# A change to a kernel

A Trainium2 kernel in Tile for eight cores. Each change is traced through the code before it is run; then its result is given, and at the end why.

## The inputs

From the reference program:

~~~python
kernel_name = 'mk_vit_tower_cls_d1_tok_img1024_r4_543267'
~~~

The reference program's inputs, by name, type and shape, before any split over the cores:

~~~text
x: bfloat16 [32, 3, 96, 96]
cls_tok: bfloat16 [1, 1, 256]
L0_tok_cls_token: bfloat16 [1, 1, 256]
L0_tok_cls_pos_embedding: bfloat16 [1, 1, 256]
L0_tok_ln1_g: bfloat16 [768]
L0_tok_ln1_b: bfloat16 [768]
L0_tok_W: bfloat16 [768, 256]
L0_tok_bias: bfloat16 [256]
L0_tok_ln2_g: bfloat16 [256]
L0_tok_ln2_b: bfloat16 [256]
L0_attn_W: bfloat16 [768, 256]
L0_attn_b: bfloat16 [768]
L0_ffn_centroids: bfloat16 [8, 256]
L0_ffn_ln_g: bfloat16 [8, 256]
L0_ffn_ln_b: bfloat16 [8, 256]
L0_ffn_w1: bfloat16 [8, 1024, 256]
L0_ffn_b1: bfloat16 [8, 1024]
L0_ffn_w2: bfloat16 [8, 256, 1024]
L0_ffn_b2: bfloat16 [8, 256]
~~~

## The kernel

This version passes the check below.

~~~python
import numpy as np
import ml_dtypes
from concourse import mybir
import concourse.bass as bass
BF = mybir.dt.bfloat16
F32 = mybir.dt.float32
FR = mybir.dt.float32r
F16 = mybir.dt.float16
OP = mybir.AluOpType
ACTF = mybir.ActivationFunctionType
AX = mybir.AxisListType
G8 = [list(range(8))]
CORES = ("core_a", "core_b", "hbm")
EPS = 1e-5
CAP = 48
NB = CAP // 16
T = 38
def input_shard_spec():
    return {
        "x": (CORES, None, None, None),
        "L0_ffn_ln_g": (CORES, None),
        "L0_ffn_ln_b": (CORES, None),
        "L0_ffn_w1": (CORES, None, None),
        "L0_ffn_b1": (CORES, None),
        "L0_ffn_w2": (CORES, None, None),
    }
def _consts():
    pos = np.arange(36)
    hy, wx = pos // 6, pos % 6
    omega = (1.0 / np.float32(10000.0) ** (np.arange(64, dtype=np.float32) / np.float32(63))).astype(np.float32)
    xx = wx[:, None].astype(np.float32) * omega[None]
    yy = hy[:, None].astype(np.float32) * omega[None]
    pe36 = np.concatenate([np.sin(xx), np.cos(xx), np.sin(yy), np.cos(yy)], 1)
    pe = np.zeros((128, 256), np.float32)
    t_of = np.arange(128) % 64
    i_of = np.arange(128) // 64
    valid = t_of < T
    for i in range(2):
        pe[64 * i + 2:64 * i + 38] = pe36
    nd = np.zeros((2, 128), np.float32)
    for b in range(2):
        nd[b] = valid & ((t_of >= 2) | ((b == 0) & (i_of == 0)))
    dup = lambda b, p: t_of[p] < 2 and not (b == 0 and i_of[p] == 0)
    L = np.zeros((3, 128, 128), np.float32)
    for li, (bs, bd) in enumerate(((0, 0), (0, 1), (1, 1))):
        for p in range(128):
            if not valid[p]:
                continue
            if dup(bd, p):
                if t_of[p] == 1 and bs == 0:
                    L[li, 0, p] = 1.0
                continue
            for q in range(128):
                if nd[bs, q] and (bs < bd or q < p):
                    L[li, q, p] = 1.0
    mask = np.zeros((128, T), np.float32)
    maskt = np.zeros((128, T), np.float32)
    delta = np.zeros((128, T), np.float32)
    s_of = np.arange(T)
    for p in range(128):
        t = t_of[p]
        if t < T:
            mask[p] = np.where(s_of > t, -1e30, 0.0)
            maskt[p] = np.where(t > s_of, -1e30, 0.0)
            delta[p, t] = 1.0
    bones = (i_of[:, None] == i_of[None, :]).astype(np.float32)
    ind = np.zeros((128, 384), np.float32)
    patch = (t_of >= 2) & valid
    ind[0, 128:256] = patch
    ind[1, 256:384] = patch
    ind[2, 256:384] = t_of == 0
    ind[3, 256:384] = t_of == 1
    ind[4, 256:384] = t_of == 1
    pe_hi = pe.astype(ml_dtypes.bfloat16).astype(np.float32)
    pe_lo = pe - pe_hi
    row0 = np.zeros((128, 256), np.float32)
    row0[0, 0:128] = 1.0
    row0[0, 128:256] = ~valid
    e256 = np.tile(256.0 * np.arange(8), (128, 1))
    cb = np.concatenate([ind, pe_hi, pe_lo, row0, mask, maskt, delta, bones, L[0], L[1], L[2], nd[0][:, None], nd[1][:, None], e256], 1)
    kmask = np.zeros((128, 4), np.float32)
    for p in range(128):
        kmask[p, (p % 64) // 16] = 1.0
    cf = np.concatenate([kmask, (nd.T - 1.0) * 1e4, np.tile(np.arange(8.0), (128, 1)), np.eye(128)], 1)
    io = np.tile((256 * np.arange(8)[:, None] + np.arange(CAP)[None]).reshape(-1), (128, 1))
    return cb.astype(ml_dtypes.bfloat16), cf.astype(np.float32), io.astype(np.float16)
def kernel(tc, ins, outs):
    nc = tc.nc
    ET = mybir.EngineType
    with tc.sbuf_pool(name="sb", bufs=1) as pool, tc.psum_pool(name="ps", bufs=8) as pp:
        with tc.manual_schedule(engines={ET.PE, ET.DVE, ET.Activation}):
            _body(tc, nc, ins, outs, pool, pp)
def _body(tc, nc, ins, outs, pool, pp):
    ins = {k: v[(slice(None),) * len(v.shape)] for k, v in ins.items()}
    out = outs[0][:, :, :]
    cb_np, cf_np, io_np = _consts()
    cb_d = nc.inline_tensor(cb_np, name="cbf")
    cf_d = nc.inline_tensor(cf_np, name="cf32")
    io_d = nc.inline_tensor(io_np, name="cio")
    V, S, P, PE, Y = nc.vector, nc.scalar, nc.gpsimd, nc.tensor, nc.sync
    R2 = range(2)
    def sb(shape, dt, name):
        return pool.tile(shape, dt, name=name)
    def ps1(shape, dt, name):
        return pp.tile(shape, dt, name=name, tag="g")
    xt = sb([72, 16, 96], BF, "xt")
    xw = sb([72, 6, 16, 16], BF, "xw")
    idb = sb([128, 128], BF, "idb")
    W = sb([128, 2, 3, 256], BF, "W")
    NCB = cb_np.shape[1]
    cb = sb([128, NCB], BF, "cb")
    cf = sb([128, cf_np.shape[1]], F32, "cf")
    io = sb([128, 8 * CAP], F16, "io")
    wq = sb([128, 6, 256], BF, "wq")
    w1 = sb([128, 8, 256], BF, "w1")
    w2 = sb([128, 2, 1024], BF, "w2")
    gb1 = sb([128, 2, 2, 3], BF, "gb1")
    vec = sb([5, 256], BF, "vec")
    b2t = sb([8, 256], BF, "b2t")
    tbias = sb([1, 256], BF, "tbias")
    rows = sb([128, 768], BF, "rows")
    cen = sb([8, 256], BF, "cen")
    fgb = sb([128, 2, 2], BF, "fgb")
    fb1 = sb([128, 8], BF, "fb1")
    zb = sb([128, 512], BF, "zb")
    onesr = sb([128, 128], FR, "onesr")
    xT = sb([128, 6, 4, 64], FR, "xT")
    xsq = sb([128, 6, 4, 64], FR, "xsq")
    gW = sb([128, 6, 258], FR, "gW")
    V.memset(zb[:], 0.0)
    P.memset(idb[:], 0.0)
    P.affine_select(out=idb[:], in_=idb[:], compare_op=OP.not_equal, fill=1.0, base=0, pattern=[[-1, 128]], channel_multiplier=1)
    V.memset(rows[:], 0.0)
    Y.dma_start(out=xt[:], in_=ins["x"].rearrange("b c (h p) w -> (b c h) p w", p=16))
    S.dma_start(out=gb1[:, 0], in_=ins["L0_tok_ln1_g"].rearrange("(a q c) -> q a c", a=2, c=3))
    Y.dma_start(out=W[:], in_=ins["L0_tok_W"].rearrange("(a q c) d -> q a c d", a=2, c=3))
    S.dma_start(out=gb1[:, 1], in_=ins["L0_tok_ln1_b"].rearrange("(a q c) -> q a c", a=2, c=3))
    S.dma_start(out=tbias[:], in_=ins["L0_tok_bias"].unsqueeze(0))
    S.preload_act_table_set("natural_log_exp_and_others")
    Y.dma_start(out=cb[:], in_=cb_d[:, :])
    for j, (nm_, ap) in enumerate((("L0_tok_ln2_g", None), ("L0_tok_ln2_b", None), ("cls_tok", 0), ("L0_tok_cls_token", 0), ("L0_tok_cls_pos_embedding", 0))):
        P.dma_start(out=vec[j:j + 1], in_=ins[nm_].unsqueeze(0) if ap is None else ins[nm_][0])
    Y.dma_start(out=wq[:], in_=ins["L0_attn_W"].rearrange("(n p) c -> p n c", p=128))
    Y.dma_start(out=rows[0:1, 0:768], in_=ins["L0_attn_b"].unsqueeze(0))
    Y.dma_start(out=cf[:], in_=cf_d[:, :])
    Y.dma_start(out=fgb[:, 0, :], in_=ins["L0_ffn_ln_g"][0].rearrange("(n p) -> p n", p=128))
    Y.dma_start(out=fgb[:, 1, :], in_=ins["L0_ffn_ln_b"][0].rearrange("(n p) -> p n", p=128))
    Y.dma_start(out=w1[:], in_=ins["L0_ffn_w1"][0].rearrange("(n p) d -> p n d", p=128))
    Y.dma_start(out=cen[:], in_=ins["L0_ffn_centroids"])
    Y.dma_start(out=w2[:], in_=ins["L0_ffn_w2"][0].rearrange("(n p) f -> p n f", p=128))
    Y.dma_start(out=io[:], in_=io_d[:, :])
    Y.dma_start(out=fb1[:], in_=ins["L0_ffn_b1"][0].rearrange("(n p) -> p n", p=128))
    Y.dma_start(out=b2t[:], in_=ins["L0_ffn_b2"])
    o = 0
    def cut(n):
        nonlocal o
        o += n
        return cb[:, o - n:o]
    ind = cut(384)[0:5]
    peh, pel = cut(256), cut(256)
    e0 = cut(128)
    inv0 = cut(128)
    mask, maskt, delta = cut(T), cut(T), cut(T)
    bones = cut(128)
    Lm = [cut(128) for _ in range(3)]
    ndc = [cut(1), cut(1)]
    e256 = cut(8)
    kmask = cf[:, 0:4]
    ndb = cf[:, 4:6]
    e8 = cf[:, 6:14]
    idf = cf[:, 14:142]
    xTp = xT[:].rearrange("p c b t -> p (c b) t")
    xsp = xsq[:].rearrange("p c b t -> p (c b) t")
    V.memset(xTp[:, :, 0:2].bitcast(F32), 0.0)
    V.memset(xTp[:, :, 38:64].bitcast(F32), 0.0)
    V.memset(xsp[:, :, 0:2].bitcast(F32), 0.0)
    V.memset(xsp[:, :, 38:64].bitcast(F32), 0.0)
    V.memset(onesr[:].bitcast(F32), 1.0)
    V.memset(gW[:, :, 256:258].bitcast(F32), 1.0)
    epst = sb([128, 2], F32, "epst")
    onesb = sb([1, 128], BF, "onesb")
    V.memset(onesb[:], 1.0)
    V.memset(epst[:, 0:1], EPS)
    V.memset(epst[:, 1:2], EPS * EPS)
    Vt = [sb([128, 16, 17], BF, f"Vt{b}") for b in R2]
    pat = sb([128, 16, 17], BF, "pat")
    P.memset(pat[:], 0.0)
    P.memset(pat[0:1, :, 16:17], 1.0)
    for b in R2:
        P.memset(Vt[b][:, :, 16:17], 1.0)
    wi = [0]
    def warm(n, on=None, w=128):
        src = zb[:, 0:w] if on is None else on
        d = ps1([128, src.shape[1]], F32, f"warm{wi[0]}")
        wi[0] += 1
        for _ in range(n):
            PE.matmul(d[:], lhsT=zb[:, 0:128], rhs=src, start=True, stop=True)
    def bits(t):
        return t[:].bitcast(BF).rearrange("p (n two) -> p n two", two=2)[:, :, 1]
    warm(26)
    xps = [ps1([128, 3, 4, 36], F32, f"xps{a}") for a in range(2)]
    xtv = xt[:].rearrange("q p (w z) -> q w p z", w=6)
    V.tensor_copy(xw[:, 0:3], xtv[:, 0:3])
    V.tensor_copy(xw[:, 3:6], xtv[:, 3:6])
    g1f = sb([128, 6], F32, "g1f")
    S.copy(g1f[:], gb1[:, 0].rearrange("p a c -> p (a c)"))
    Wv = W[:].rearrange("p a c d -> p (a c) d")
    b1f = gb1[:, 1].rearrange("p a c -> p (a c)")
    for a in range(2):
        for w in range(6):
            PE.matmul(xps[a][:, :, :, w::6].rearrange("p c b h -> p b c h"), lhsT=xw[:, w, a * 8:a * 8 + 8].rearrange("q p z -> q (p z)"),
                      rhs=idb[0:72, 0:72], start=True, stop=True)
        if a == 0:
            warm(2)
    ccp = ps1([128, 256], F32, "ccp")
    def pe_cc(ks):
        for k in ks:
            PE.matmul(ccp[:], lhsT=b1f[:, k:k + 1].broadcast_to([128, 128]), rhs=Wv[:, k], start=(k == 0), stop=False)
    pe_cc((0, 1))
    def gwv(k):
        V.tensor_scalar(gW[:, k, 0:256], Wv[:, k], g1f[:, k:k + 1], None, OP.mult)
    def gws(k):
        S.activation(gW[:, k, 0:256], Wv[:, k], ACTF.Copy, scale=g1f[:, k:k + 1])
    def xte(k):
        V.tensor_copy(xT[:, 3 * k:3 * k + 3, :, 2:38], xps[k][:])
    def xse(k):
        S.activation(xsq[:, 3 * k:3 * k + 3, :, 2:38], xps[k][:], ACTF.Square)
    P.tensor_scalar(gW[:, 2, 0:256], Wv[:, 2], g1f[:, 2:3], None, OP.mult)
    gwv(0), gwv(1), xte(0), xte(1)
    gws(3), gws(4), gws(5)
    cbs = sb([128, 256], F32, "cbs")
    xse(0)
    xse(1)
    def rsq(dst, var, eps=None, scale=1.0, bias=0.0):
        S.activation(dst, var, ACTF.Ln, bias=epst[:, 0:1] if eps is None else eps, scale=scale)
        S.activation(dst, dst, ACTF.Exp, scale=-0.5, bias=bias)
    def each(shape, dt, name):
        return [sb(shape, dt, f"{name}{b}") for b in R2]
    F = [128, 256]
    C1 = [128, 1]
    nm, msq, var, r1, r2, ra = (each(C1, F32, n) for n in ("nm", "msq", "var", "r1", "r2", "ra"))
    epm = each(C1, F32, "epm")
    u, z, wg, h, att, h1 = (each(F, F32, n) for n in ("u", "z", "wg", "h", "att", "hh"))
    st = [[sb([128, 6], F32, f"st{s}{b}") for b in R2] for s in range(3)]
    mv = [[sb([128, 2], F32, f"mv{s}{b}") for b in R2] for s in range(2)]
    xs0 = each(F, BF, "xs0")
    xsT = each([128, 2, 128], BF, "xsT")
    q = each([128, 2, 128], BF, "q")
    k_ = each([128, 2, 128], BF, "k")
    km = each([128, 4, 2, 128], BF, "km")
    WT = sb([128, 2, 768], BF, "WT")
    wps = {}
    def pe_wt(c):
        wps[c] = ps1([128, 768], BF, f"wps{c}")
        for n in range(6):
            PE.transpose(wps[c][:, n * 128:(n + 1) * 128], wq[:, n, c * 128:(c + 1) * 128], idb[:])
    yps, xp, qp, kp, vp = {}, {}, {}, {}, {}
    qps = {}
    def xTb(t, k, b):
        return t[:, k, 2 * b:2 * b + 2].rearrange("p i t -> p (i t)")
    def pe_y(b):
        yps[b] = ps1([128, 258], F32, f"yps{b}")
        for k in range(6):
            PE.matmul(yps[b][:], lhsT=xTb(xT, k, b), rhs=gW[:, k], start=(k == 0), stop=(k == 5))
    def pe_q(b):
        qps[b] = ps1([128, 128], F32, f"qps{b}")
        for k in range(6):
            PE.matmul(qps[b][:], lhsT=xTb(xsq, k, b), rhs=onesr[:], start=(k == 0), stop=(k == 5))
    csp = ps1([128, 256], F32, "csp")
    csb = sb([128, 256], F32, "csb")
    for j, k in enumerate((0, 3, 1, 4, 2, 5)):
        PE.matmul(csp[:], lhsT=onesr[:], rhs=gW[:, k, 0:256], start=(j == 0), stop=(j == 5))
    S.activation(csb[:], csp[:], ACTF.Copy, scale=-1.0 / 768)
    pe_y(0)
    pe_q(0)
    pe_cc((2, 3, 4, 5))
    PE.matmul(ccp[:], lhsT=onesb[:], rhs=tbias[:], start=False, stop=True)
    gbp = ps1([128, 2, 256], F32, "gbp")
    PE.matmul(gbp[:, 0], lhsT=ind[:, 128:256], rhs=vec[:], start=True, stop=True)
    PE.matmul(gbp[:, 1], lhsT=ind[:, 256:384], rhs=vec[:], start=True, stop=False)
    PE.matmul(gbp[:, 1], lhsT=idb[:], rhs=peh, start=False, stop=False)
    PE.matmul(gbp[:, 1], lhsT=idb[:], rhs=pel, start=False, stop=True)
    pe_y(1)
    pe_q(1)
    mrp = ps1([1, 128], F32, "mrp")
    for k in range(6):
        PE.matmul(mrp[:], lhsT=onesr[:, 0:1], rhs=xTb(xT, k, 1), start=(k == 0), stop=(k == 5))
    csr = sb([1, 256], FR, "csr")
    mrs = sb([1, 128], FR, "mrs")
    pe_wt(0)
    drep = sb([128, T, 8], BF, "drep")
    P.tensor_copy(drep[:], delta.unsqueeze(2).broadcast_to([128, T, 8]))
    fgf = sb([128, 2], F32, "fgf")
    P.tensor_copy(fgf[:], fgb[:, 0])
    fb1f = sb([128, 8], F32, "fb1f")
    cenm = sb([8, 1], F32, "cenm")
    cens = sb([8, 256], F32, "cens")
    cenc = sb([8, 256], F32, "cenc")
    w1u = sb([128, 2, 1024], BF, "w1u")
    w1T = sb([128, 2, 1024], BF, "w1T")
    w2T = sb([128, 8, 256], BF, "w2T")
    wp1, wp2 = {}, {}
    def pe_w1(c):
        wp1[c] = ps1([128, 1024], BF, f"w1p{c}")
        for n in range(8):
            PE.transpose(wp1[c][:, n * 128:(n + 1) * 128], w1[:, n, c * 128:(c + 1) * 128], idb[:])
    def pe_w2(hh):
        wp2[hh] = ps1([128, 4, 256], BF, f"w2p{hh}")
        for n in range(4):
            for c in range(2):
                PE.transpose(wp2[hh][:, n, c * 128:(c + 1) * 128], w2[:, c, (hh * 4 + n) * 128:(hh * 4 + n + 1) * 128], idb[:])
    def s_msq(b):
        S.activation(msq[b][:], yps[b][:, 256:257], ACTF.Square, scale=1.0 / 768)
    def v_nm(b):
        V.tensor_copy(nm[b][:], yps[b][:, 256:257])
    def v_var(b):
        V.tensor_scalar(epm[b][:], msq[b][:], -1.0, EPS, OP.mult, OP.add)
        V.scalar_tensor_tensor(var[b][:], qps[b][:, 0:1], 1.0 / 768, msq[b][:], OP.mult, OP.max)
    def v_u(b):
        V.scalar_tensor_tensor(u[b][:], csb[:], nm[b][:], yps[b][:, 0:256], OP.mult, OP.add)
    def r_ln1(b):
        rsq(r1[b][:], var[b][:], eps=epm[b][:])
    def v_z(b):
        V.scalar_tensor_tensor(z[b][:], u[0][:] if b == 0 else yps[1][:, 0:256], r1[b][:], cbs[:], OP.mult, OP.add)
    def v_bs(s, b, t):
        V.bn_stats(st[s][b][:], t)
    def v_ba(s, b):
        V.bn_aggr(mv[s][b][:], st[s][b][:])
    def v_w(b):
        V.scalar_tensor_tensor(wg[b][:], z[b][:], mv[0][b][:, 0:1], GB[:, 0], OP.subtract, OP.mult)
    def v_h(b):
        V.scalar_tensor_tensor(h[b][:], wg[b][:], r2[b][:], GB[:, 1], OP.mult, OP.add)
    def v_xs0(b):
        V.tensor_scalar(xs0[b][:], h[b][:], mv[1][b][:, 0:1], ra[b][:], OP.subtract, OP.mult)
    def pe_xp(b):
        xp[b] = ps1([128, 2, 128], BF, f"xp{b}")
        for c in range(2):
            PE.transpose(xp[b][:, c], xs0[b][:, c * 128:(c + 1) * 128], idb[:])
    def ev_w1(eng, c, lo, hi):
        (V.tensor_copy if eng is V else S.copy)(w1u[:, c, lo:hi], wp1[c][:, lo:hi])
    def sc_w1(c):
        P.tensor_scalar(w1T[:, c], w1u[:, c], fgf[:, c:c + 1], None, OP.mult)
    GB = sb([128, 2, 256], F32, "GB")
    s_msq(0)
    v_nm(0)
    v_var(0)
    r_ln1(0)
    S.copy(cbs[:], ccp[:])
    v_u(0)
    S.copy(GB[:], gbp[:])
    S.activation(csr[:], csp[0:1, :], ACTF.Copy, scale=-1.0 / 768)
    v_z(0)
    v_bs(0, 0, z[0][:])
    s_msq(1)
    S.copy(mrs[:], mrp[:])
    PE.matmul(yps[1][:, 0:256], lhsT=mrs[:], rhs=csr[:], start=False, stop=True, skip_group_check=True)
    pe_wt(1)
    pe_w1(0)
    pe_w1(1)
    v_ba(0, 0)
    rsq(r2[0][:], mv[0][0][:, 1:2])
    v_w(0)
    warm(2, bits(wg[0]))
    v_var(1)
    r_ln1(1)
    v_h(0)
    S.copy(WT[:, 0], wps[0][:])
    S.copy(WT[:, 1], wps[1][:])
    v_z(1)
    warm(2, bits(z[1]))
    v_bs(1, 0, h[0][:])
    warm(2, bits(h[0]))
    v_bs(0, 1, z[1][:])
    v_ba(1, 0)
    rsq(ra[0][:], mv[1][0][:, 1:2])
    v_ba(0, 1)
    rsq(r2[1][:], mv[0][1][:, 1:2])
    v_w(1)
    warm(2, bits(wg[1]))
    v_xs0(0)
    pe_xp(0)
    v_h(1)
    S.copy(xsT[0][:], xp[0][:])
    v_bs(1, 1, h[1][:])
    v_ba(1, 1)
    rsq(ra[1][:], mv[1][1][:, 1:2])
    v_xs0(1)
    def pe_qk(b):
        kp[b] = ps1([128, 2, 128], F32, f"kp{b}")
        qp[b] = ps1([128, 2, 128], F32, f"qp{b}")
        for n in (2, 3, 0, 1):
            dst = (qp if n < 2 else kp)[b][:, n % 2]
            PE.matmul(dst, lhsT=rows[:, n * 128:(n + 1) * 128], rhs=e0, start=True, stop=False)
            for c in range(2):
                PE.matmul(dst, lhsT=WT[:, c, n * 128:(n + 1) * 128], rhs=xsT[b][:, c], start=False, stop=(c == 1))
    def pe_v(b):
        vp[b] = ps1([128, 256], F32, f"vp{b}")
        PE.matmul(vp[b][:], lhsT=e0, rhs=rows[:, 512:768], start=True, stop=False)
        for c in range(2):
            PE.matmul(vp[b][:], lhsT=xsT[b][:, c], rhs=WT[:, c, 512:768], start=False, stop=(c == 1))
    def s_Vt(b):
        S.copy(Vt[b][:, :, 0:16], vp[b][:].rearrange("p (h d) -> p h d", d=16))
    def v_km(b, v):
        V.tensor_scalar(km[b][:, v], k_[b][:], kmask[:, v:v + 1], None, OP.mult)
    def s_km(b):
        S.activation(km[b][:, 0], k_[b][:], ACTF.Copy, scale=kmask[:, 0:1])
    mrep = mask.unsqueeze(1).broadcast_to([128, 8, T])
    mtrep = maskt.unsqueeze(1).broadcast_to([128, 8, T])
    sps, stp, negm, Dm, PT = {}, {}, {}, {}, {}
    def pe_M(tab, b, r):
        t = tab[b, r] = ps1([128, 304], F32, f"{'s' if tab is sps else 't'}ps{b}{r}")
        PE.matmul(t[:], lhsT=idb[:], rhs=mrep if tab is sps else mtrep, start=True, stop=False, skip_group_check=True)
    def pe_S(b, r):
        rs = slice(64 * r, 64 * r + 64)
        t = sps[b, r]
        for hf in range(2):
            for i in range(2):
                os_ = slice(64 * i, 64 * i + 64)
                PE.matmul(t[os_, hf * 152:hf * 152 + 152], lhsT=q[b][rs, hf, os_], rhs=km[b][rs, :, hf, 64 * i:64 * i + T],
                          start=False, stop=(hf == 1), skip_group_check=True)
    def v_max(b, r):
        negm[b, r] = sb([128, 8], BF, f"negm{b}{r}")
        V.tensor_reduce(negm[b, r][:], sps[b, r][:].rearrange("p (a s) -> p a s", s=T), AX.X, OP.max, negate=True)
    def v_D(b, r):
        Dm[b, r] = sb([128, T, 8], BF, f"D{b}{r}")
        V.tensor_tensor(Dm[b, r][:], drep[:], negm[b, r][:].unsqueeze(1).broadcast_to([128, T, 8]), OP.mult)
    def pe_ST(b, r):
        rs = slice(64 * r, 64 * r + 64)
        t = stp[b, r]
        for hf in range(2):
            for i in range(2):
                os_ = slice(64 * i, 64 * i + 64)
                for v in range(4):
                    PE.matmul(t[os_, hf * 152 + v * T:hf * 152 + (v + 1) * T], lhsT=km[b][rs, v, hf, os_], rhs=q[b][rs, hf, 64 * i:64 * i + T],
                              start=False, stop=False, skip_group_check=True)
    def pe_D(b, r):
        t = stp[b, r]
        PE.matmul(t[:], lhsT=bones, rhs=Dm[b, r][:].rearrange("p t a -> p a t"), start=False, stop=True, skip_group_check=True)
    def s_exp(b, r):
        t = stp[b, r]
        PT[b, r] = sb([128, 8, T], BF, f"PT{b}{r}")
        S.activation(PT[b, r][:].rearrange("p a t -> p (a t)"), t[:], ACTF.Exp, scale=0.25)
    ops = {}
    def pe_AV(b, rr=(0, 1)):
        if -1 in rr:
            ops[b] = ps1([128, 272], F32, f"op{b}")
            PE.matmul(ops[b][:], lhsT=inv0, rhs=pat[:].rearrange("p h d -> p (h d)"), start=True, stop=False, skip_group_check=True)
        op = ops[b]
        for r in rr:
            for i in range(2 if r >= 0 else 0):
                ks = slice(64 * i, 64 * i + T)
                for rem in range(8):
                    hf, v = divmod(rem, 4)
                    hd = hf * 8 + r * 4 + v
                    PE.matmul(op[ks, hd * 17:hd * 17 + 17], lhsT=PT[b, r][ks, rem], rhs=Vt[b][ks, hd], start=False, stop=True, skip_group_check=True)
    rc = each([128, 16], F32, "rc")
    def v_att(b, j):
        oi = ops[b][:].rearrange("p (h d) -> p h d", d=17)
        if j == 0:
            V.reciprocal(rc[b][:], oi[:, :, 16])
        elif j == 1:
            V.tensor_tensor(att[b][:].rearrange("p (h d) -> p h d", d=16), oi[:, :, 0:16], rc[b][:].unsqueeze(2).broadcast_to([128, 16, 16]), OP.mult)
        else:
            (P if b == 0 else V).tensor_tensor(h1[b][:], h[b][:], att[b][:], OP.add)
    cT = sb([128, 2, 8], F32, "cT")
    def pe_cent():
        for c in range(2):
            PE.transpose(cTp[:, c], cenc[:, c * 128:(c + 1) * 128], idf[0:8, 0:8])
    pe_qk(0)
    S.copy(k_[0][:], kp[0][:])
    S.copy(q[0][:], qp[0][:])
    pe_M(sps, 0, 0), pe_M(sps, 0, 1)
    pe_xp(1)
    for v in (1, 2):
        v_km(0, v)
    V.tensor_copy(xsT[1][:], xp[1][:])
    v_km(0, 3)
    s_km(0)
    pe_v(0)
    s_Vt(0)
    pe_M(sps, 1, 0), pe_M(sps, 1, 1)
    pe_S(0, 0)
    pe_S(0, 1)
    ev_w1(S, 0, 0, 1024)
    sc_w1(0)
    v_max(0, 0)
    v_max(0, 1)
    pe_qk(1)
    S.copy(k_[1][:], kp[1][:])
    S.copy(q[1][:], qp[1][:])
    s_km(1)
    for v in (1, 2, 3):
        v_km(1, v)
    v_D(0, 0)
    v_D(0, 1)
    pe_M(stp, 0, 0), pe_M(stp, 0, 1)
    pe_ST(0, 0)
    pe_ST(0, 1)
    pe_v(1)
    s_Vt(1)
    S.activation(cens[:], cen[:], ACTF.Copy, scale=-1.0 / 256, accum_out=cenm[:])
    P.tensor_scalar(cenc[:], cen[:], cenm[:], None, OP.add)
    pe_S(1, 0)
    pe_S(1, 1)
    pe_D(0, 0)
    s_exp(0, 0)
    pe_D(0, 1)
    s_exp(0, 1)
    v_max(1, 0)
    v_max(1, 1)
    v_D(1, 0)
    v_D(1, 1)
    pe_M(stp, 1, 0), pe_M(stp, 1, 1)
    pe_ST(1, 0)
    pe_ST(1, 1)
    pe_AV(0, (-1,))
    pe_D(1, 0)
    s_exp(1, 0)
    pe_D(1, 1)
    s_exp(1, 1)
    pe_AV(0, (0, 1))
    v_att(0, 0)
    v_att(0, 1)
    pe_AV(1, (-1, 0))
    pe_AV(1, (1,))
    v_att(0, 2)
    v_att(1, 0)
    v_att(1, 1)
    cTp = ps1([128, 2, 8], F32, "cTp")
    pe_cent()
    V.tensor_copy(cT[:], cTp[:])
    S.activation(w1T[:, 1], wp1[1][:], ACTF.Copy, scale=fgf[:, 1:2])
    ev_w1(S, 1, 0, 1024)
    warm(3, w=512)
    mx8 = sb([128, 2, 8], F32, "mx8")
    mx = mx8[:, :, 0]
    ix8 = sb([128, 2, 8], mybir.dt.uint32, "ix8")
    lv = sb([128, 2, 2], F32, "lv")
    s2 = sb([128, 2], F32, "s2")
    slot = sb([128, 2], F32, "slot")
    hT = each([128, 2, 128], F32, "hT")
    ge = each([128, 8], F32, "ge")
    t1 = each([128, 8], F32, "tt")
    m2 = each(C1, F32, "mm")
    ns2 = each(C1, F32, "ns2")
    oh = each([128, 8], BF, "oh")
    Pm = each([128, 8 * CAP], BF, "Pm")
    xn = each(F, BF, "xn")
    base = each(F, F32, "base")
    hp, rawp, posp = {}, {}, {}
    def pe_hT(b):
        hp[b] = ps1([128, 2, 128], F32, f"hp{b}")
        for c in range(2):
            PE.transpose(hp[b][:, c], h1[b][:, c * 128:(c + 1) * 128], idf)
        S.copy(hT[b][:], hp[b][:])
    def pe_raw(b):
        rawp[b] = ps1([128, 8], F32, f"rawp{b}")
        for c in range(2):
            PE.matmul(rawp[b][:], lhsT=hT[b][:, c], rhs=cT[:, c], start=(c == 0), stop=(c == 1))
    def v_bn3(b):
        V.bn_stats(st[2][b][:], h1[b][:])
    def v_lv(b):
        V.bn_aggr(lv[:, b], st[2][b][:])
    def v_oh(b, j):
        if j == 0:
            V.max(mx8[:, b], rawp[b][:])
        elif j == 1:
            V.max_index(ix8[:, b], mx8[:, b], rawp[b][:])
        else:
            V.tensor_tensor(oh[b][:], e8, ix8[:, b, 0:1].broadcast_to([128, 8]), OP.is_equal)
    def pe_pos(b):
        posp[b] = ps1([128, 8], F32, f"posp{b}")
        PE.matmul(posp[b][:], lhsT=idb[:], rhs=e256, start=True, stop=False)
        if b == 1:
            PE.matmul(posp[b][:], lhsT=Lm[1], rhs=oh[0][:], start=False, stop=False)
        PE.matmul(posp[b][:], lhsT=Lm[2 * b], rhs=oh[b][:], start=False, stop=True)
    def v_slot(b, j):
        if j == 0:
            V.tensor_tensor_reduce(out=t1[b][:], in0=oh[b][:], in1=posp[b][:], scale=1.0, scalar=0.0, op0=OP.mult, op1=OP.add, accum_out=slot[:, b:b + 1])
        else:
            V.tensor_scalar(Pm[b][:], io[:], slot[:, b:b + 1], None, OP.is_equal)
    def pe_b1():
        b1p = ps1([128, 8], F32, "b1p")
        for f in range(8):
            for c in range(2):
                PE.matmul(b1p[:, f:f + 1], lhsT=w1u[:, c, f * 128:(f + 1) * 128], rhs=fgb[:, 1, c:c + 1], start=(c == 0), stop=(c == 1))
        return b1p
    def s_rs2():
        S.activation(s2[:], lv[:, :, 1], ACTF.Ln, bias=epst[:, 1:2], scale=1.0 + EPS)
        for b in R2:
            S.activation(s2[:, b:b + 1], s2[:, b:b + 1], ACTF.Exp, scale=-0.5, bias=ndb[:, b:b + 1])
    def v_ns2(b):
        V.scalar_tensor_tensor(ns2[b][:], lv[:, b, 0:1], -1.0, s2[:, b:b + 1], OP.mult, OP.mult)
    def s_xn(b):
        S.activation(xn[b][:], h1[b][:], ACTF.Identity, scale=s2[:, b:b + 1], bias=ns2[b][:])
    dp = {}
    pe_hT(0)
    v_att(1, 2)
    v_bn3(1)
    v_bn3(0)
    v_lv(1)
    v_lv(0)
    pe_hT(1)
    warm(1, w=512)
    pe_raw(0)
    pe_raw(1)
    s_rs2()
    v_oh(0, 0)
    v_oh(0, 1)
    v_ns2(0)
    v_oh(1, 0)
    v_ns2(1)
    v_oh(1, 1)
    v_oh(0, 2)
    v_oh(1, 2)
    warm(1, w=256)
    pe_pos(0)
    pe_pos(1)
    s_xn(0)
    s_xn(1)
    v_slot(0, 0)
    v_slot(1, 0)
    v_slot(0, 1)
    v_slot(1, 1)
    cntp = ps1([128, 8], F32, "cntp")
    PE.matmul(cntp[:], lhsT=ndc[0].broadcast_to([128, 128]), rhs=oh[0][:], start=True, stop=False)
    PE.matmul(cntp[:], lhsT=ndc[1].broadcast_to([128, 128]), rhs=oh[1][:], start=False, stop=True)
    pe_w2(0)
    S.copy(w2T[:, 0:4], wp2[0][:])
    cmx = sb([128, 1], F32, "cmx")
    send = [sb([128, 8, CAP], BF, "send0"), sb([128, 8, CAP + 2], BF, "send1")]
    V.tensor_reduce(cmx[:], cntp[:], AX.X, OP.max)
    V.tensor_copy(send[1][:, :, CAP:CAP + 2], cmx[:].unsqueeze(2).broadcast_to([128, 8, 2]))
    for c in R2:
        dp[c] = ps1([128, 8 * CAP], F32, f"dp{c}")
        for b in R2:
            PE.matmul(dp[c][:], lhsT=xn[b][:, c * 128:(c + 1) * 128], rhs=Pm[b][:], start=(b == 0), stop=(b == 1))
    b1p = pe_b1()
    recv = [sb([128, 8, CAP], BF, "recv0"), sb([128, 8, CAP + 2], BF, "recv1")]
    ysend = [sb([128, 256], BF, f"ysend{k}") for k in range(NB)]
    yr = [sb([128, 256], BF, f"yr{k}") for k in range(NB)]
    fin = each([128, 8, 256], BF, "fin")
    mine = each(F, BF, "mine")
    def extra(r):
        pmx, sx = [], sb([128, 2], F32, f"x{r}slot")
        V.tensor_scalar(sx[:], slot[:], float(-CAP * r), None, OP.add)
        for b in R2:
            pmx.append(sb([128, 8 * CAP], BF, f"x{r}Pm{b}"))
            V.tensor_scalar(pmx[b][:], io[:], sx[:, b:b + 1], None, OP.is_equal)
        sendx = sb([128, 8, 2 * CAP], BF, f"x{r}send")
        recvx = sb([128, 8, 2 * CAP], BF, f"x{r}recv")
        for c in R2:
            dpx = ps1([128, 8 * CAP], F32, f"x{r}dp{c}")
            for b in R2:
                PE.matmul(dpx[:], lhsT=xn[b][:, c * 128:(c + 1) * 128], rhs=pmx[b][:], start=(b == 0), stop=(b == 1))
            V.tensor_copy(sendx[:, :, c * CAP:(c + 1) * CAP], dpx[:].rearrange("p (e j) -> p e j", j=CAP))
        with tc.collective(replica_groups=G8, shared_outs=[recvx[:]], sems=1) as cc:
            n = cc.remote_dma_broadcast_einops(recvx[:], sendx[:], remote_sem=cc.sems[0], rearrange="R p S f -> S p R f")
            cc.wait_inc(cc.sems[0], n, acquire=[recvx[:]])
        hidx = sb([128, 8, 8 * CAP], BF, f"x{r}hid")
        for f in range(8):
            fpx = ps1([128, 8 * CAP], F32, f"x{r}fp{f}")
            for c in R2:
                PE.matmul(fpx[:], lhsT=w1T[:, c, f * 128:(f + 1) * 128], rhs=recvx[:, :, c * CAP:(c + 1) * CAP], start=(c == 0), stop=(c == 1))
            V.tensor_scalar(hidx[:, f], fpx[:], fb1f[:, f:f + 1], 0.0, OP.add, OP.max)
        ysx = sb([128, NB, 256], BF, f"x{r}ys")
        yrx = sb([128, NB, 256], BF, f"x{r}yr")
        for k in range(NB):
            ypx = ps1([128, 256], F32, f"x{r}yp{k}")
            for f in range(8):
                PE.matmul(ypx[:], lhsT=hidx[:, f].rearrange("p (q k) -> p k q", k=NB)[:, k], rhs=w2T[:, f], start=(f == 0), stop=(f == 7))
            V.tensor_copy(ysx[:, k], ypx[:])
        with tc.collective(replica_groups=G8, shared_outs=[yrx[:]], sems=1) as cc:
            n = cc.remote_dma_broadcast_einops(yrx[:], ysx[:], remote_sem=cc.sems[0], rearrange="R (S a) k d -> S (R a) k d")
            cc.wait_inc(cc.sems[0], n, acquire=[yrx[:]])
        for b in R2:
            ptx = ps1([128, NB, 128], BF, f"x{r}pt{b}")
            for k in range(NB):
                PE.transpose(ptx[:, k], pmx[b][:].rearrange("p (q k) -> p k q", k=NB)[:, k], idb[:])
            pmtx = sb([128, NB, 128], BF, f"x{r}pmt{b}")
            V.tensor_copy(pmtx[:], ptx[:])
            fox = ps1([128, 256], F32, f"x{r}fo{b}")
            for k in range(NB):
                PE.matmul(fox[:], lhsT=pmtx[:, k], rhs=yrx[:, k], start=(k == 0), stop=(k == NB - 1))
            V.scalar_tensor_tensor(mine[b][:], fox[:], alpha[:, b:b + 1], mine[b][:], OP.mult, OP.add)
    with tc.collective(replica_groups=G8, shared_outs=[recv[0][:], recv[1][:]] + [t[:] for t in yr] + [t[:] for t in fin], sems=6 + NB) as cc:
        sems = cc.sems
        for c in range(2):
            dst = send[c][:, :, 0:CAP]
            src = dp[c][:].rearrange("p (e j) -> p e j", j=CAP)
            if c == 0:
                V.tensor_copy(dst, src)
            else:
                S.copy(dst, src)
        nr = [cc.remote_dma_broadcast_einops(recv[c][:], send[c][:], remote_sem=sems[0 if c == 0 else 5 + NB], rearrange="R p S f -> S p R f") for c in R2]
        for c in R2:
            cc.wait_inc(sems[0 if c == 0 else 5 + NB], nr[c], acquire=[recv[c][:]])
        flag = sb([1, 1], mybir.dt.int32, "flag")
        r3 = sb([128, 2], F32, "r3")
        alpha = sb([128, 2], F32, "alpha")
        nr3 = sb([128, 2], F32, "nr3")
        def tail(f):
            if f == 0:
                rsq(r3[:], lv[:, :, 1])
            elif f == 2:
                V.tensor_tensor(alpha[:], mx, r3[:], OP.mult)
                V.tensor_scalar(alpha[:], alpha[:], -80.0, None, OP.max)
                V.scalar_tensor_tensor(nr3[:], lv[:, :, 0], -1.0, r3[:], OP.mult, OP.mult)
                V.tensor_scalar(r3[:], r3[:], 1.0, None, OP.add)
            elif f == 3:
                S.activation(alpha[:], alpha[:], ACTF.Exp, scale=-1.0)
            elif f == 4:
                V.tensor_scalar(alpha[:], alpha[:], 1.0, None, OP.add)
                V.reciprocal(alpha[:], alpha[:])
            elif f == 7:
                S.copy(PmT[:], ptp[:])
        V.tensor_tensor(fb1f[:], b1p[:], fb1[:], OP.add)
        pe_w2(1)
        S.copy(w2T[:, 4:8], wp2[1][:])
        ptp = ps1([128, 2, NB, 128], BF, "ptp")
        for b in R2:
            for k in range(NB):
                PE.transpose(ptp[:, b, k], Pm[b][:].rearrange("p (q k) -> p k q", k=NB)[:, k], idb[:])
        PmT = sb([128, 2, NB, 128], BF, "PmT")
        ohp = ps1([8, 2, 128], BF, "ohp")
        for b in R2:
            PE.transpose(ohp[:, b], oh[b][:], idb[:])
        ohT = sb([8, 2, 128], BF, "ohT")
        V.tensor_copy(ohT[:], ohp[:])
        hid = sb([128, 8, 8, CAP], BF, "hid")
        yp = {}
        fps = {}
        def pe_w1f(f, c):
            if c == 0:
                fps[f] = ps1([128, 8 * CAP], F32, f"fp{f}")
            PE.matmul(fps[f][:], lhsT=w1T[:, c, f * 128:(f + 1) * 128], rhs=recv[c][:, :, 0:CAP], start=(c == 0), stop=(c == 1))
        def ev_f(f):
            hv = hid[:, f].rearrange("p r j -> p (r j)")
            if f % 2 == 0:
                V.tensor_scalar(hv, fps[f][:], fb1f[:, f:f + 1], 0.0, OP.add, OP.max)
            else:
                S.activation(hv, fps[f][:], ACTF.Relu, bias=fb1f[:, f:f + 1])
        def pe_y2(k, f):
            if f == 0:
                yp[k] = ps1([128, 256], F32, f"yp{k}")
            PE.matmul(yp[k][:], lhsT=hid[:, f].rearrange("p r j -> p (r j)").rearrange("p (q k) -> p k q", k=NB)[:, k], rhs=w2T[:, f], start=(f == 0), stop=(f == 7))
        nk = {}
        def send_y(k):
            (V.tensor_copy if k != 1 else S.copy)(ysend[k][:], yp[k][:])
            nk[k] = cc.remote_dma_broadcast_einops(yr[k][:], ysend[k][:], remote_sem=sems[5 + k], rearrange="R (S a) d -> S (R a) d")
        for f in (0, 1):
            pe_w1f(f, 0)
        for f in range(8):
            if f > 1:
                pe_w1f(f, 0)
            pe_w1f(f, 1)
            ev_f(f)
            tail(f)
            if f >= 3:
                pe_y2(0, f - 3)
        flagf = sb([1, 1], F32, "flagf")
        V.tensor_reduce(flagf[:], recv[1][0:1, :, CAP], AX.X, OP.max)
        V.tensor_copy(flag[:], flagf[:])
        for b in R2:
            S.activation(base[b][:], h1[b][:], ACTF.Identity, scale=r3[:, b:b + 1], bias=nr3[:, b:b + 1])
        for f in range(2):
            pe_y2(1, f)
        for f in range(5, 8):
            pe_y2(0, f)
        send_y(0)
        for f in range(2, 8):
            pe_y2(1, f)
        send_y(1)
        for f in range(8):
            pe_y2(2, f)
        send_y(2)
        ov_ = out.rearrange("(r b i) t d -> b i t r d", i=2, b=2)
        ns = []
        fo = [ps1([128, 256], F32, f"fo{b}") for b in R2]
        for b in R2:
            PE.matmul(fo[b][:], lhsT=ohT[:, b], rhs=b2t[:], start=True, stop=False)
        for k in range(NB):
            cc.wait_inc(sems[5 + k], nk[k], acquire=[yr[k][:]])
            for b in R2:
                PE.matmul(fo[b][:], lhsT=PmT[:, b, k], rhs=yr[k][:], start=False, stop=(k == NB - 1))
        for b in R2:
            V.scalar_tensor_tensor(mine[b][:], fo[b][:], alpha[:, b:b + 1], base[b][:], OP.mult, OP.add)
            for i in R2:
                sl = slice(64 * i, 64 * i + T)
                ns.append(cc.remote_dma_broadcast_einops(fin[b][sl], mine[b][sl], remote_sem=sems[1 + 2 * b + i], repeat="R p f -> S p R f"))
        for b in R2:
            for i in R2:
                cc.wait_inc(sems[1 + 2 * b + i], ns[2 * b + i], acquire=[fin[b][64 * i:64 * i + T]])
                Y.dma_start(out=ov_[b, i], in_=fin[b][64 * i:64 * i + T])
    cnt = nc.values_load(flag[0:1, 0:1], min_val=0, max_val=146)
    with tc.If(cnt > CAP):
        extra(1)
        with tc.If(cnt > 2 * CAP):
            extra(2)
            with tc.If(cnt > 3 * CAP):
                extra(3)
        fin2 = each([128, 8, 256], BF, "finx")
        for b in R2:
            with tc.collective(replica_groups=G8, shared_outs=[fin2[b][:]], sems=1) as cc:
                n = cc.remote_dma_broadcast_einops(fin2[b][:], mine[b][:], remote_sem=cc.sems[0], repeat="R p f -> S p R f")
                cc.wait_inc(cc.sems[0], n, acquire=[fin2[b][:]])
            for i in R2:
                Y.dma_start(out=ov_[b, i], in_=fin2[b][64 * i:64 * i + T])
~~~

## The check

Each version is built for the chip and then run in the instruction-level simulator with its race detector on. The run must end, and the outputs must be finite and agree with the reference within bounds. A version can fail by a data race, a semaphore race, a deadlock, NaN or inf, wrong values, a read of memory that it has not written, or a refusal by the build. The simulator fills memory that was never written with NaN and refuses most reads of bytes that still belong to an earlier tile. Tile gives a tile its slot at its first write; tiles of one tag take their slots in the order in which the code first writes them, while other ready work may be reordered; a deadlock over slots is found when the kernel is built.

## Change 1, to the kernel above

~~~diff
--- before.py
+++ after.py
@@ -134,12 +134,16 @@
     Y.dma_start(out=xt[:], in_=ins["x"].rearrange("b c (h p) w -> (b c h) p w", p=16))
     S.dma_start(out=gb1[:, 0], in_=ins["L0_tok_ln1_g"].rearrange("(a q c) -> q a c", a=2, c=3))
     Y.dma_start(out=W[:], in_=ins["L0_tok_W"].rearrange("(a q c) d -> q a c d", a=2, c=3))
-    S.dma_start(out=gb1[:, 1], in_=ins["L0_tok_ln1_b"].rearrange("(a q c) -> q a c", a=2, c=3))
-    S.dma_start(out=tbias[:], in_=ins["L0_tok_bias"].unsqueeze(0))
+    g1f = sb([128, 6], F32, "g1f")
+    Wv = W[:].rearrange("p a c d -> p (a c) d")
     S.preload_act_table_set("natural_log_exp_and_others")
+    Y.dma_start(out=gb1[:, 1], in_=ins["L0_tok_ln1_b"].rearrange("(a q c) -> q a c", a=2, c=3))
     Y.dma_start(out=cb[:], in_=cb_d[:, :])
     for j, (nm_, ap) in enumerate((("L0_tok_ln2_g", None), ("L0_tok_ln2_b", None), ("cls_tok", 0), ("L0_tok_cls_token", 0), ("L0_tok_cls_pos_embedding", 0))):
+        if j == 3:
+            P.tensor_scalar(gW[:, 2, 0:256], Wv[:, 2], g1f[:, 2:3], None, OP.mult)
         P.dma_start(out=vec[j:j + 1], in_=ins[nm_].unsqueeze(0) if ap is None else ins[nm_][0])
+    Y.dma_start(out=tbias[:], in_=ins["L0_tok_bias"].unsqueeze(0))
     Y.dma_start(out=wq[:], in_=ins["L0_attn_W"].rearrange("(n p) c -> p n c", p=128))
     Y.dma_start(out=rows[0:1, 0:768], in_=ins["L0_attn_b"].unsqueeze(0))
     Y.dma_start(out=cf[:], in_=cf_d[:, :])
@@ -200,23 +204,18 @@
     warm(26)
     xps = [ps1([128, 3, 4, 36], F32, f"xps{a}") for a in range(2)]
     xtv = xt[:].rearrange("q p (w z) -> q w p z", w=6)
-    V.tensor_copy(xw[:, 0:3], xtv[:, 0:3])
-    V.tensor_copy(xw[:, 3:6], xtv[:, 3:6])
-    g1f = sb([128, 6], F32, "g1f")
+    V.tensor_copy(xw[:, 0:4], xtv[:, 0:4])
+    S.copy(xw[:, 4:6], xtv[:, 4:6])
     S.copy(g1f[:], gb1[:, 0].rearrange("p a c -> p (a c)"))
-    Wv = W[:].rearrange("p a c d -> p (a c) d")
     b1f = gb1[:, 1].rearrange("p a c -> p (a c)")
     for a in range(2):
         for w in range(6):
             PE.matmul(xps[a][:, :, :, w::6].rearrange("p c b h -> p b c h"), lhsT=xw[:, w, a * 8:a * 8 + 8].rearrange("q p z -> q (p z)"),
                       rhs=idb[0:72, 0:72], start=True, stop=True)
-        if a == 0:
-            warm(2)
     ccp = ps1([128, 256], F32, "ccp")
     def pe_cc(ks):
         for k in ks:
             PE.matmul(ccp[:], lhsT=b1f[:, k:k + 1].broadcast_to([128, 128]), rhs=Wv[:, k], start=(k == 0), stop=False)
-    pe_cc((0, 1))
     def gwv(k):
         V.tensor_scalar(gW[:, k, 0:256], Wv[:, k], g1f[:, k:k + 1], None, OP.mult)
     def gws(k):
@@ -225,12 +224,9 @@
         V.tensor_copy(xT[:, 3 * k:3 * k + 3, :, 2:38], xps[k][:])
     def xse(k):
         S.activation(xsq[:, 3 * k:3 * k + 3, :, 2:38], xps[k][:], ACTF.Square)
-    P.tensor_scalar(gW[:, 2, 0:256], Wv[:, 2], g1f[:, 2:3], None, OP.mult)
-    gwv(0), gwv(1), xte(0), xte(1)
-    gws(3), gws(4), gws(5)
+    xte(0), gwv(0), gwv(1), xte(1), gwv(5)
     cbs = sb([128, 256], F32, "cbs")
-    xse(0)
-    xse(1)
+    xse(0), gws(3), gws(4), xse(1)
     def rsq(dst, var, eps=None, scale=1.0, bias=0.0):
         S.activation(dst, var, ACTF.Ln, bias=epst[:, 0:1] if eps is None else eps, scale=scale)
         S.activation(dst, dst, ACTF.Exp, scale=-0.5, bias=bias)
@@ -267,12 +263,22 @@
         for k in range(6):
             PE.matmul(qps[b][:], lhsT=xTb(xsq, k, b), rhs=onesr[:], start=(k == 0), stop=(k == 5))
     csp = ps1([128, 256], F32, "csp")
-    csb = sb([128, 256], F32, "csb")
-    for j, k in enumerate((0, 3, 1, 4, 2, 5)):
-        PE.matmul(csp[:], lhsT=onesr[:], rhs=gW[:, k, 0:256], start=(j == 0), stop=(j == 5))
-    S.activation(csb[:], csp[:], ACTF.Copy, scale=-1.0 / 768)
-    pe_y(0)
-    pe_q(0)
+    g1b = gb1[:, 0].rearrange("p a c -> p (a c)")
+    def pe_cs(k):
+        PE.matmul(csp[:], lhsT=g1b[:, k:k + 1].broadcast_to([128, 128]), rhs=Wv[:, k], start=(k == 0), stop=(k == 5))
+    def pe_y0(k):
+        PE.matmul(yps[0][:], lhsT=xTb(xT, k, 0), rhs=gW[:, k], start=(k == 0), stop=(k == 5))
+    def pe_q0(k):
+        PE.matmul(qps[0][:], lhsT=xTb(xsq, k, 0), rhs=onesr[:], start=(k == 0), stop=(k == 5))
+    yps[0] = ps1([128, 258], F32, "yps0")
+    qps[0] = ps1([128, 128], F32, "qps0")
+    for k in range(6):
+        pe_cs(k)
+    pe_q0(0), pe_q0(1), pe_q0(2)
+    pe_y0(0), pe_y0(1), pe_y0(2)
+    pe_cc((0, 1))
+    pe_y0(3), pe_y0(4), pe_y0(5)
+    pe_q0(3), pe_q0(4), pe_q0(5)
     pe_cc((2, 3, 4, 5))
     PE.matmul(ccp[:], lhsT=onesb[:], rhs=tbias[:], start=False, stop=True)
     gbp = ps1([128, 2, 256], F32, "gbp")
@@ -281,13 +287,12 @@
     PE.matmul(gbp[:, 1], lhsT=idb[:], rhs=peh, start=False, stop=False)
     PE.matmul(gbp[:, 1], lhsT=idb[:], rhs=pel, start=False, stop=True)
     pe_y(1)
-    pe_q(1)
     mrp = ps1([1, 128], F32, "mrp")
     for k in range(6):
         PE.matmul(mrp[:], lhsT=onesr[:, 0:1], rhs=xTb(xT, k, 1), start=(k == 0), stop=(k == 5))
+    pe_q(1)
     csr = sb([1, 256], FR, "csr")
     mrs = sb([1, 128], FR, "mrs")
-    pe_wt(0)
     drep = sb([128, T, 8], BF, "drep")
     P.tensor_copy(drep[:], delta.unsqueeze(2).broadcast_to([128, T, 8]))
     fgf = sb([128, 2], F32, "fgf")
@@ -312,16 +317,16 @@
     def s_msq(b):
         S.activation(msq[b][:], yps[b][:, 256:257], ACTF.Square, scale=1.0 / 768)
     def v_nm(b):
-        V.tensor_copy(nm[b][:], yps[b][:, 256:257])
+        V.tensor_scalar(nm[b][:], yps[b][:, 256:257], -1.0 / 768, None, OP.mult)
     def v_var(b):
         V.tensor_scalar(epm[b][:], msq[b][:], -1.0, EPS, OP.mult, OP.add)
         V.scalar_tensor_tensor(var[b][:], qps[b][:, 0:1], 1.0 / 768, msq[b][:], OP.mult, OP.max)
     def v_u(b):
-        V.scalar_tensor_tensor(u[b][:], csb[:], nm[b][:], yps[b][:, 0:256], OP.mult, OP.add)
+        V.scalar_tensor_tensor(u[b][:], csp[:], nm[b][:], yps[b][:, 0:256], OP.mult, OP.add)
     def r_ln1(b):
         rsq(r1[b][:], var[b][:], eps=epm[b][:])
     def v_z(b):
-        V.scalar_tensor_tensor(z[b][:], u[0][:] if b == 0 else yps[1][:, 0:256], r1[b][:], cbs[:], OP.mult, OP.add)
+        V.scalar_tensor_tensor(z[b][:], u[0][:] if b == 0 else yps[1][:, 0:256], r1[b][:], ccp[:] if b == 0 else cbs[:], OP.mult, OP.add)
     def v_bs(s, b, t):
         V.bn_stats(st[s][b][:], t)
     def v_ba(s, b):
@@ -345,15 +350,16 @@
     v_nm(0)
     v_var(0)
     r_ln1(0)
+    v_u(0)
+    S.activation(csr[:], csp[0:1, :], ACTF.Copy, scale=-1.0 / 768)
+    S.copy(GB[:], gbp[:])
     S.copy(cbs[:], ccp[:])
-    v_u(0)
-    S.copy(GB[:], gbp[:])
-    S.activation(csr[:], csp[0:1, :], ACTF.Copy, scale=-1.0 / 768)
     v_z(0)
     v_bs(0, 0, z[0][:])
     s_msq(1)
     S.copy(mrs[:], mrp[:])
     PE.matmul(yps[1][:, 0:256], lhsT=mrs[:], rhs=csr[:], start=False, stop=True, skip_group_check=True)
+    pe_wt(0)
     pe_wt(1)
     pe_w1(0)
     pe_w1(1)
@@ -364,15 +370,15 @@
     v_var(1)
     r_ln1(1)
     v_h(0)
-    S.copy(WT[:, 0], wps[0][:])
-    S.copy(WT[:, 1], wps[1][:])
+    v_bs(1, 0, h[0][:])
+    warm(2, bits(h[0]))
+    v_ba(1, 0)
     v_z(1)
     warm(2, bits(z[1]))
-    v_bs(1, 0, h[0][:])
-    warm(2, bits(h[0]))
+    S.copy(WT[:, 0], wps[0][:])
+    rsq(ra[0][:], mv[1][0][:, 1:2])
+    S.copy(WT[:, 1], wps[1][:])
     v_bs(0, 1, z[1][:])
-    v_ba(1, 0)
-    rsq(ra[0][:], mv[1][0][:, 1:2])
     v_ba(0, 1)
     rsq(r2[1][:], mv[0][1][:, 1:2])
     v_w(1)
~~~

### Trace

1. The diff, hunk by hunk.
 - DMA block: `gb1[:, 1]` and `tbias` move to the sync queue. `g1f` and `Wv` are declared earlier. The Pool op writing `gW[:, 2, 0:256]` moves into the `vec` loop at `j == 3`.
 - Patch stage: `xw` is split 4/2 between Vector and Scalar. `warm(2)` and the early `pe_cc((0, 1))` go.
 - Evacuations: `gW` index 5 moves to Vector, and the `xte`/`xse` order changes.
 - Column sums: `csb` goes. `csp` now comes from bf16 `g1b` and `Wv`. `yps0`, `qps0` and `ccp` are filled in interleaved order.
 - `pe_q(1)` and `pe_wt(0)` move later.
 - `v_nm` now scales by -1/768, `v_u` reads `csp`, and `v_z(0)` reads `ccp`.
 - Scalar and Vector orders change around `cbs`, `GB`, `csr`, `WT` and the second statistics.

2. Moved DMAs. `gb1[:, 1]` is read first by `pe_cc((0, 1))`, far below its load. `tbias` is read by the `onesb` matmul, also below its load. `W` is loaded by the sync `dma_start` printed before `Wv` is used. All three have a producer earlier in the code, so Tile draws ordinary read-after-write edges. These loads are closed.

3. The moved Pool op: `P.tensor_scalar(gW[:, 2, 0:256], Wv[:, 2], g1f[:, 2:3], None, OP.mult)`. Who writes its three operands?
 - `gW[:, 2, 0:256]` is the output. The later memset touches only columns 256:258, so the ranges are disjoint.
 - `Wv[:, 2]` is written by the `W` load above it.
 - `g1f[:, 2:3]` has one writer in the whole kernel: `S.copy(g1f[:], gb1[:, 0].rearrange("p a c -> p (a c)"))`. That line stands after `warm(26)`, the `xps` allocation and the `xw` copies.

4. Run the loop. At j = 0, 1, 2 the three `vec` rows are queued. At j = 3 the Pool multiply is traced, then the fourth row. At that moment `g1f` has been declared by `sb([128, 6], F32, "g1f")` and nothing has written it.

5. Could the scheduler place the Scalar copy first? Dependencies come from the access history in traced order. At the Pool read there is no earlier write of `g1f`, so no read-after-write edge exists. When the copy is traced later, the edge it forms against the Pool op is write-after-read, so the copy waits for the Pool read. Pool is outside `manual_schedule`, but that edge points the wrong way for any reordering to help. The declaration moved up; the writer did not.

6. The consequence: `g1f` gets its slot at its first write, so this read concerns bytes no instruction has filled. The simulator would supply NaN or object to the read. Those bytes would scale slab 2 of `gW`, which `pe_y0(2)` and `pe_y(1)` consume. `g1f` is a fresh tile name in a one-buffer pool, so no earlier tile of that name supplies data. This is a certain failure on every schedule.

7. Patch stage. `xw[:, 0:4]` on Vector and `xw[:, 4:6]` on Scalar cover w = 0..5, and the matmuls read all six. `gW` slabs: 0, 1 and 5 Vector, 3 and 4 Scalar, 2 Pool; six of six are written. Apart from slab 2, the scalars used by `gwv` and `gws` are read after the `g1f` copy.

8. Accumulation groups. `csp` starts at k = 0 and stops at k = 5. `qps0` runs 0, 1, 2 then 3, 4, 5, and `yps0` the same. `ccp` starts at k = 0 in `pe_cc((0, 1))` and ends with the `tbias` matmul. Each is its own one-bank tile, so a start in one cannot clear bits belonging to another.

9. PSUM slots, tag `g`, eight. First writes run warm0, xps0, xps1, csp, qps0, yps0, ccp, gbp: eight. yps1 then needs warm0's slot, free after its matmuls. mrp and qps1 follow, and xps0 and xps1 are released by `xte`/`xse`, already queued. wps0 now comes after the `mrs`/`csr` matmul and can take a released slot such as qps0's, since `v_var(0)` does not wait on it. No cycle is visible here.

10. Signs in the first norm. Before, `csb` = -csp/768 times the raw sum. Now `csp` times -sum/768. The product is the same. `csr` keeps its -1/768 with the raw `mrs`. For `b == 1`, `nm` is unused.

11. `v_u(0)` operands: `csp[:]` and `yps[0][:, 0:256]` are both PSUM tensors in one VectorE instruction. Before, `csb` was SBUF. The Trainium skill's PSUM page allows one PSUM tensor input per VectorE instruction, and says a second is read as zeros on trn2 without an error. So the centred sum would lose `yps`: a second, independent fault. Whether the build refuses it or the simulator models it is not settled by the printed lines. `v_z(0)` has `u` in SBUF and only `ccp` in PSUM, so it is legal.

12. Later reorders. `v_bs(1, 0, ...)` and `v_ba(1, 0)` precede `rsq(ra[0][:], ...)`. `WT` copies follow both transposes and precede `pe_qk(0)`. `cbs` is written before `v_z(1)`. These close.

13. Weighing. Two faults stand: the read of `g1f` before its only writer, and the double PSUM input of `v_u(0)`. The first is earlier in the code, precedes any arithmetic on `gW`, and holds on every schedule. The forecast is failure through a read of never-written memory, with a build refusal as the main alternative.

Verdict before the run: it reads memory that it has not written, or goes out of bounds (chance of passing: 4 in 100).

### Result

The version was refused by the build.

~~~text
AssertionError: scalar_tensor_tensor: in0 and in1 cannot both be in PSUM; an instruction reads at most one non-scalar input from PSUM (copy one to SBUF first)
~~~

## Why change 1 failed

Another version passed the same check. Against the failing version:

~~~diff
--- before.py
+++ after.py
@@ -139,10 +139,12 @@
     S.preload_act_table_set("natural_log_exp_and_others")
     Y.dma_start(out=gb1[:, 1], in_=ins["L0_tok_ln1_b"].rearrange("(a q c) -> q a c", a=2, c=3))
     Y.dma_start(out=cb[:], in_=cb_d[:, :])
-    for j, (nm_, ap) in enumerate((("L0_tok_ln2_g", None), ("L0_tok_ln2_b", None), ("cls_tok", 0), ("L0_tok_cls_token", 0), ("L0_tok_cls_pos_embedding", 0))):
-        if j == 3:
-            P.tensor_scalar(gW[:, 2, 0:256], Wv[:, 2], g1f[:, 2:3], None, OP.mult)
+    VEC = (("L0_tok_ln2_g", None), ("L0_tok_ln2_b", None), ("cls_tok", 0), ("L0_tok_cls_token", 0), ("L0_tok_cls_pos_embedding", 0))
+    def load_vec(j):
+        nm_, ap = VEC[j]
         P.dma_start(out=vec[j:j + 1], in_=ins[nm_].unsqueeze(0) if ap is None else ins[nm_][0])
+    for j in range(3):
+        load_vec(j)
     Y.dma_start(out=tbias[:], in_=ins["L0_tok_bias"].unsqueeze(0))
     Y.dma_start(out=wq[:], in_=ins["L0_attn_W"].rearrange("(n p) c -> p n c", p=128))
     Y.dma_start(out=rows[0:1, 0:768], in_=ins["L0_attn_b"].unsqueeze(0))
@@ -224,6 +226,9 @@
         V.tensor_copy(xT[:, 3 * k:3 * k + 3, :, 2:38], xps[k][:])
     def xse(k):
         S.activation(xsq[:, 3 * k:3 * k + 3, :, 2:38], xps[k][:], ACTF.Square)
+    P.tensor_scalar(gW[:, 2, 0:256], Wv[:, 2], g1f[:, 2:3], None, OP.mult)
+    load_vec(3)
+    load_vec(4)
     xte(0), gwv(0), gwv(1), xte(1), gwv(5)
     cbs = sb([128, 256], F32, "cbs")
     xse(0), gws(3), gws(4), xse(1)
@@ -263,6 +268,7 @@
         for k in range(6):
             PE.matmul(qps[b][:], lhsT=xTb(xsq, k, b), rhs=onesr[:], start=(k == 0), stop=(k == 5))
     csp = ps1([128, 256], F32, "csp")
+    csb = sb([128, 256], F32, "csb")
     g1b = gb1[:, 0].rearrange("p a c -> p (a c)")
     def pe_cs(k):
         PE.matmul(csp[:], lhsT=g1b[:, k:k + 1].broadcast_to([128, 128]), rhs=Wv[:, k], start=(k == 0), stop=(k == 5))
@@ -274,6 +280,7 @@
     qps[0] = ps1([128, 128], F32, "qps0")
     for k in range(6):
         pe_cs(k)
+    S.activation(csb[:], csp[:], ACTF.Copy, scale=-1.0 / 768)
     pe_q0(0), pe_q0(1), pe_q0(2)
     pe_y0(0), pe_y0(1), pe_y0(2)
     pe_cc((0, 1))
@@ -317,12 +324,12 @@
     def s_msq(b):
         S.activation(msq[b][:], yps[b][:, 256:257], ACTF.Square, scale=1.0 / 768)
     def v_nm(b):
-        V.tensor_scalar(nm[b][:], yps[b][:, 256:257], -1.0 / 768, None, OP.mult)
+        V.tensor_copy(nm[b][:], yps[b][:, 256:257])
     def v_var(b):
         V.tensor_scalar(epm[b][:], msq[b][:], -1.0, EPS, OP.mult, OP.add)
         V.scalar_tensor_tensor(var[b][:], qps[b][:, 0:1], 1.0 / 768, msq[b][:], OP.mult, OP.max)
     def v_u(b):
-        V.scalar_tensor_tensor(u[b][:], csp[:], nm[b][:], yps[b][:, 0:256], OP.mult, OP.add)
+        V.scalar_tensor_tensor(u[b][:], csb[:], nm[b][:], yps[b][:, 0:256], OP.mult, OP.add)
     def r_ln1(b):
         rsq(r1[b][:], var[b][:], eps=epm[b][:])
     def v_z(b):
~~~

The deciding rule is in the message: `in0 and in1 cannot both be in PSUM`. The Trainium skill's PSUM page states the same limit of one PSUM tensor input per VectorE instruction, so the two agree.

Change 1 removed `csb` and wrote `V.scalar_tensor_tensor(u[b][:], csp[:], nm[b][:], yps[b][:, 0:256], OP.mult, OP.add)`. Both `csp` and `yps0` come from `ps1`, whose pool is `tc.psum_pool`, so in0 and in1 are PSUM tensors. `nm[b]` is a `[128, 1]` SBUF scalar and does not count. The message names no tile, but the printed code leaves only this call: `v_u(0)` is the only `scalar_tensor_tensor` in the changed code with two PSUM tensors. `v_var` pairs `qps` with SBUF `msq`, and `v_z(0)` pairs SBUF `u[0]` with `ccp`.

In the kernel before the change, `csb`, an SBUF copy of `csp` scaled by -1/768, protected `v_u`. The repair restores it: the `csb` allocation, `S.activation(csb[:], csp[:], ACTF.Copy, scale=-1.0 / 768)`, `csb[:]` in `v_u`, and the unscaled `v_nm`, so the factor is applied once. This is a cure, since `csb` is in SBUF and leaves `yps[b]` as the only PSUM tensor input of `v_u`; the product is unchanged.

On a chip. The build refuses this version, so no program exists and nothing reaches a chip.

The trace in hindsight. Step 13 went wrong. Step 11 had found the two PSUM inputs, yet left open "Whether the build refuses it or the simulator models it", and step 13 ranked the `g1f` read first because it is "earlier in the code". An operand-placement fault is decidable from the printed instruction while the program is built. The `g1f` read was forecast as a simulator fault, and the simulator runs only on a built program. Position in the code should not have decided between the two stages.

Step 6 called the `g1f` failure certain; that is not run, as the build stopped this version. Its reasoning from the code still stands: the Pool multiply was traced before `S.copy(g1f[:], ...)`. The passing version does not have that fault, because it places the multiply and `load_vec(3)`, `load_vec(4)` after the copy.

To carry over. When a change drops an SBUF copy so that VectorE reads an accumulator directly, check that the instruction's other tensor input is not also in PSUM. Rank such an operand fault, which the build can refuse, above a fault that only the run can show.
